# A change to a kernel

A Trainium2 kernel in raw Bass. Each change is traced through the code before it is run; then its result is given, and at the end why.

## The inputs

The reference program's inputs, by name, type and shape:

~~~text
x: float32 [1, 256, 256]
ctx_1024: float32 [1, 4096, 256]
fside_BxSxS2_0: float32 [1, 256, 4096]
mask_BxSxS2_ik1: int32 [1, 256, 4096]
mask_Bx1xS2_bf1: bool [1, 1, 4096]
L0_xattn_wq_k: float32 [256, 256]
L0_xattn_wq_b: float32 [256]
L0_xattn_wk_k: float32 [256, 256]
L0_xattn_wk_b: float32 [256]
L0_xattn_wv_k: float32 [256, 256]
L0_xattn_wv_b: float32 [256]
L0_xattn_wo_k: float32 [256, 256]
L0_xattn_wo_b: float32 [256]
L0_attn_Wq: float32 [256, 256]
L0_attn_Wk: float32 [256, 256]
L0_attn_Wv: float32 [256, 256]
L0_attn_Wo: float32 [256, 256]
L0_ffn_router_w: float32 [256, 8]
L0_ffn_router_b: float32 [8]
L0_ffn_expert_w: float32 [8, 256, 256]
L0_ffn_expert_b: float32 [8, 256]
L1_xattn_wq_kernel: float32 [256, 256]
L1_xattn_wq_bias: float32 [256]
L1_xattn_wk_kernel: float32 [256, 256]
L1_xattn_wk_bias: float32 [256]
L1_xattn_wv_kernel: float32 [256, 256]
L1_xattn_wv_bias: float32 [256]
L1_xattn_wo_kernel: float32 [256, 256]
L1_xattn_wo_bias: float32 [256]
L1_attn_g: float32 [1, 1, 256]
L1_attn_b: float32 [1, 1, 256]
L1_attn_w_qkv: float32 [256, 3072]
L1_attn_w_out: float32 [1024, 256]
L1_attn_b_out: float32 [256]
L1_ffn_Wg: float32 [8, 256]
L1_ffn_W1: float32 [8, 512, 256]
L1_ffn_W2: float32 [8, 256, 512]
L1_ffn_W3: float32 [8, 512, 256]
L2_xattn_Wk: float32 [256, 256]
L2_xattn_bk: float32 [256]
L2_xattn_Wv: float32 [256, 256]
L2_xattn_bv: float32 [256]
L2_xattn_Wq: float32 [256, 256]
L2_xattn_bq: float32 [256]
L2_xattn_Wo: float32 [256, 256]
L2_xattn_bo: float32 [256]
L2_attn_W1: float32 [256, 256]
L2_attn_b1: float32 [256]
L2_attn_W2: float32 [256, 256]
L2_attn_b2: float32 [256]
L2_attn_W3: float32 [256, 256]
L2_attn_b3: float32 [256]
L2_attn_W4: float32 [256, 256]
L2_attn_b4: float32 [256]
L2_ffn_Wg: float32 [8, 256, 256]
L2_ffn_Wu: float32 [8, 256, 256]
L2_ffn_Wd: float32 [8, 256, 256]
L2_ffn_Wr: float32 [256, 8]
L2_ffn_temperature: float32 [1]
L3_xattn_Wq: float32 [256, 256]
L3_xattn_bq: float32 [256]
L3_xattn_Wk: float32 [256, 256]
L3_xattn_bk: float32 [256]
L3_xattn_Wv: float32 [256, 256]
L3_xattn_bv: float32 [256]
L3_xattn_Wo: float32 [256, 256]
L3_xattn_bo: float32 [256]
L3_attn_gamma: float32 [256]
L3_attn_beta: float32 [256]
L3_attn_Wg: float32 [256, 256]
L3_attn_bg: float32 [256]
L3_attn_Wc: float32 [256, 256]
L3_attn_bc: float32 [256]
L3_ffn_w1: float32 [256, 1024]
L3_ffn_b1: float32 [1024]
L3_ffn_w2: float32 [1024, 256]
L3_ffn_b2: float32 [256]
~~~

## The kernel

This version passes the check below. Parts that the changes do not touch are left out, as marked.

~~~python
import math
from contextlib import ExitStack
import concourse.bass as bass
from concourse import mybir
F32 = mybir.dt.float32
BF16 = mybir.dt.bfloat16
F16 = mybir.dt.float16
I32 = mybir.dt.int32
U32 = mybir.dt.uint32
U8 = mybir.dt.uint8
ALU = mybir.AluOpType
ACT = mybir.ActivationFunctionType
AX = mybir.AxisListType
P = 128
D = 256
NT = 256
QT = NT // P
# ... lines 18 to 20 left out
H = 16
HD = D // H
# ... lines 23 to 25 left out
GROUP = 4
NGROUP = KT // GROUP
UNROLL = 4
Q_SCALE = float(HD) ** -0.5
# ... lines 30 to 40 left out
R_MAX = 2 * HD
R_MASK = R_MAX + 3
R_LOW = R_MASK + 1
R_ALL = R_LOW + HD
HIGH, LOW = 0, 1
K_PIECES = [(half, part, half * HROWS + row) for part, row in ((HIGH, 0), (HIGH, HD), (LOW, R_LOW)) for half in range(HALVES)]
Q_PIECES = [(slice(0, 2 * HD), half * HROWS) for half in range(HALVES)] + \
           [(slice(0, HD), half * HROWS + R_LOW) for half in range(HALVES)]
# ... lines 49 to 63 left out
def key_tile(i):
    g, j = i // GROUP, i % GROUP
    return HKEYS // P * (j // 2) + 2 * GROUP_AT.index(g) + j % 2
def chunk_keys(j):
    n = NCHUNK // HALVES
# ... lines 69 to 75 stand in the diff
        ctx.callback(self.clear)
    def clear(self):
        for sem in self.made.values():
            self.nc.sync.sem_clear(sem)
            self.nc.release_semaphore(sem)
# ... lines 81 to 105 left out
        self.S = S
# ... lines 107 to 144 left out
def norm_dve(c, dve, S, src, dst, n=0):
# ... lines 146 to 156 left out
def norm_pool(c, pool, S, n=0):
    pool.wait_ge(S("norm_var"), n + 1)
    pool.tensor_tensor(c.rstd[:, :], c.var[:, :], c.minus_half[:, :], ALU.pow).then_inc(S("norm_rstd"), 1)
def turn_pe(c, pe, S, src, bank, name):
    for ct in range(CT):
        for t in range(QT):
            ins = pe.transpose(c.ps[:, bank, ct * NT + t * P:ct * NT + (t + 1) * P],
                               src[:, t, ct * P:(ct + 1) * P], c.ident[:, :])
    ins.then_inc(S(name), 1)
def keep_warm(c, pe, n, bank=7):
    for _ in range(n):
        pe.matmul(c.ps[:, bank, :], c.identb[:, :], c.idle[:, :], start=True, stop=True)
# ... lines 169 to 176 left out
def add_stream_dve(c, dve, S, bank):
    dve.tensor_tensor(c.x[:, :, :], c.ps[:, bank, :].rearrange("p (t d) -> p t d", t=QT), c.x[:, :, :],
                      ALU.add).then_inc(S("x_added"), 1)
    dve.wait_ge(S("x_added"), 1)
class Operands:
    def __init__(self, c, ctx):
        self.c = c
        self.kop = ctx.enter_context(c.nc.sbuf_tensor("kop", [P, UNROLL, HKEYS], F16))
        self.vraw = ctx.enter_context(c.nc.sbuf_tensor("vraw", [P, UNROLL, KT * HD], F32))
        self.S = Sems(c.nc, ctx, "ops")
    def load_piece(self, eng, l, h, piece):
        u = h % UNROLL
        if piece < len(K_PIECES):
            half, part, at = K_PIECES[piece]
            eng.dma_start(self.kop[at:at + HD, u, :],
                          self.c.kparts[l, part, HD * h:HD * (h + 1), half * HKEYS:(half + 1) * HKEYS])\
# ... lines 193 to 207 left out
class QueryParts:
# ... lines 209 to 239 left out
    def high_of(self, act, S, whole):
        for mt in range(CT):
            act.wait_ge(S("q_whole"), mt + 1)
            act.activation(self.half(self.qp[:, HIGH, :], mt), self.half(whole, mt), ACT.Copy).then_inc(S("q_part0"), 1)
# ... lines 244 to 258 left out
def project_context(c):
# ... lines 260 to 266 left out
    AHEAD = 3
# ... lines 268 to 270 left out
    SUM_AT = 6 * GROUP
# ... lines 272 to 281 left out
    with ExitStack() as ctx:
        S = Sems(nc, ctx, "kv")
        sb = lambda name, shape, dt: ctx.enter_context(nc.sbuf_tensor(name, shape, dt))
        vst = sb("vst", [P, VSLOTS, H, VB, HD], F32)
# ... lines 286 to 334 left out
        kept = c.att[:, :, :]
        @block.sync
        def _(sp):
# ... lines 338 to 357 left out
            for l in range(LAYERS):
                for n in range(NK):
# ... lines 360 to 382 left out
                    if l == 2 and n == FIND_AT + 11:
                        sp.wait_ge(S("blind_stored"), 16 * QT)
                        sp.dma_start(blind, c.blind_row.rearrange("n o -> o n").to_broadcast((P, NT))).then_inc(S("blind_loaded"), 16)
# ... lines 386 to 396 left out
        def _(pe):
# ... lines 398 to 435 left out
            for k in range(KT):
                if k == SUM_AT:
# ... lines 438 to 459 left out
        def _(act):
# ... lines 461 to 474 left out
            def weight_high(name, l):
                act.activation(w_parts[name][:, l, HIGH, :, :], w32[name][:, l, :, :], ACT.Copy,
                               scale=w_scale[name][:, l:l + 1]).then_inc(S(f"{name}_high"), 1)
            def context_high(j):
                act.activation(ctxp[:, HIGH, :, chunk_cols(j)], ctx32[:, :, chunk_cols(j)], ACT.Copy,
# ... lines 480 to 488 left out
            act.dma_start(bv[:, :, :].rearrange("p l n -> p (l n)"),
                          c.a["bv4"].rearrange("(o l) n -> o (l n)", o=1).to_broadcast((P, LAYERS * D))).then_inc(S("bv_loaded"), 16)
# ... lines 491 to 505 left out
            for j in range(2 * AHEAD):
                context_high(j)
            act.wait_ge(S("bk_scaled"), 1)
            for u, (l, n) in enumerate(units):
                if u == EARLY:
                    act.wait_ge(S("x_turned"), 1)
                    act.activation(c.xT[:, :, :], c.ps[:, X_BANK, :].rearrange("p (t n) -> p t n", t=CT), ACT.Copy)\
# ... lines 513 to 518 left out
                if u < NCHUNK - 2 * AHEAD:
                    context_high(2 * AHEAD + u)
# ... lines 521 to 528 left out
        def _(dve):
# ... lines 530 to 568 left out
            def set_scales():
# ... lines 570 to 583 left out
                by_layer = lambda a: a[:, :].unsqueeze(2).to_broadcast((P, LAYERS, CT))
# ... lines 585 to 596 left out
            stage_values(0, 0, SUM_AT)
            find_bounds()
            stage_values(0, SUM_AT, 2)
            set_scales()
            stage_values(0, SUM_AT + 2, KT - SUM_AT - 2)
# ... lines 602 to 605 left out
            for j in range(AHEAD):
# ... lines 607 to 619 left out
            def mask_factors(n):
# ... lines 621 to 627 left out
                if n % 2 == 0:
                    if i > 0:
                        dve.wait_ge(S("g_masked"), i)
                    dve.scalar_tensor_tensor(out=kept, in0=c.neg_k[:, two, :], scalar=0.0,
                                             in1=blind.unsqueeze(1).to_broadcast((P, 2, NT)), op0=ALU.is_equal, op1=ALU.add)\
# ... lines 633 to 636 left out
            for l in range(LAYERS):
                for n in range(NK):
# ... lines 639 to 648 left out
                    if l == 0 and n % 2 == 1 and AHEAD + n // 2 < NCHUNK:
                        context_low(AHEAD + n // 2)
# ... lines 651 to 657 left out
        def _(pool):
# ... lines 659 to 676 left out
            pool.tensor_tensor(root[:, :], base[:, :], exponents[:, :], ALU.pow).then_inc(S("root"), 1)
# ... lines 678 to 682 left out
            for n in range(LAYERS * PIECES):
# ... lines 684 to 694 left out
                if n == CLEAR_AT:
# ... lines 696 to 700 left out
                    pool.tensor_tensor(c.qop[:, :, :], c.qop[:, :, :], sighted[:, :].unsqueeze(1).to_broadcast((P, H, NT)), ALU.mult)\
                        .then_inc(S("sighted"), 1)
def fill_constants(c, pool, S):
# ... lines 704 to 713 left out
    pool.memset(c.den16[:, HD:HD + 1], 1.0).then_inc(S("later_placed"), 1)
# ... lines 715 to 720 left out
def queries(c, l, ctx):
    S = Sems(c.nc, ctx, f"q{l}")
    sb = lambda name, shape, dt: ctx.enter_context(c.nc.sbuf_tensor(f"{name}_q{l}", shape, dt))
# ... lines 724 to 730 left out
    stage = Stage(S)
    stage.blind = blind
    @stage.vector
# ... lines 734 to 744 left out
    @stage.gpsimd
# ... lines 746 to 749 left out
    @stage.tensor
# ... lines 751 to 761 left out
    @stage.scalar
    def _(act):
        act.activation(warm[:, :], c.ones[:, 0:1], ACT.Exp).then_inc(S("table"), 1)
        act.wait_ge(S("x_turned"), 1)
        act.activation(c.xT[:, :, :], c.ps[:, 0, :].rearrange("p (t n) -> p t n", t=CT), ACT.Copy)\
# ... lines 767 to 772 left out
    @stage.sync
    def _(sp):
# ... lines 775 to 777 left out
        if l == KEYED:
            sp.wait_ge(S("unit_row_set"), 1)
            for half in range(HALVES):
                at = half * HROWS + R_MASK
                sp.dma_start(c.qop[at:at + 1, :, :], unit_row[:, :].unsqueeze(1).to_broadcast((1, H, NT)))\
                  .then_inc(S("mask_placed"), 16)
        q.store(sp, S)
        q.load_half(sp, S, 0)
        q.load_rest(sp, S)
    return stage
def attend(c, l, by_query, weighted, ctx, asked, load_next):
    nc = c.nc
# ... lines 790 to 802 stand in the diff
    vop = sb("vop", [P, 2, KT, 32], F32)
    prob = sb("prob", [P, NP, GROUP * NT], F32)
    used = sb("used", [P, NP, GROUP * NT], F32) if weighted else prob
    best = sb("best", [P, 2, SC], F32)
    nmax = sb("nmax", [P, 2, QT], F32)
    mrest = sb("mrest", [P, 2, 2, QT], F32)
# ... lines 809 to 814 stand in the diff
        part = sb("part", [P, 4, QT, NGROUP // 2], F32)
        scale = sb("scale", [P, 4, QT, NGROUP // 2], F32)
        product = sb("product", [P, QT, NGROUP // 2], F32)
        pairs = sb("pairs", [P, QT, NGROUP // 4], F32)
        others = sb("others", [P, 2, QT], F32)
        den = sb("den", [P, 2, QT], F32)
    warm = sb("warm", [P, 1], F32)
    stage = Stage(S)
    pair = lambda b: c.ps[:, b:b + 2, :].rearrange("p b n -> p (b n)")
    first_banks = [pair(0), pair(3), pair(5)]
    last_first = [max(n for n in range(FIRST) if n % 3 == r) for r in range(3)]
    st_order = sorted((1, 2), key=lambda r: last_first[r])
# ... lines 827 to 832 stand in the diff
    @stage.sync
    def _(sp):
        sp.dma_start(c.bo[:, :], c.a["bo4"][l:l + 1, :].to_broadcast((P, D))).then_inc(S("bias"), 16)
        sp.dma_start(c.wo[:, :, :], c.a["wo4"][l, :, :].rearrange("(t p) n -> p t n", p=P)).then_inc(S("wo"), 16)
        if l + 1 < LAYERS:
            if asked is not None:
# ... lines 839 to 850 left out
    @stage.tensor
    def _(pe):
# ... lines 853 to 856 left out
        def ring_bank():
            i = slots.next()
            if i >= RING:
                pe.wait_ge(S("s_read"), i - RING + 1)
            elif i < 2:
                pe.wait_ge(S("first_read"), last_first[0] + 1)
            return c.ps[:, i % RING, :]
# ... lines 864 to 870 left out
        def by_keys(h, g):
# ... lines 872 to 874 left out
            elif (n - 2) % NGROUP in SHIELD:
# ... lines 876 to 880 left out
            for j in (0, 2, 1, 3):
                half, at = divmod(key_tile(g * GROUP + j) * P, HKEYS)
                rows = half_rows(half)
                added = by_query and g not in SHIELD and g not in own
# ... lines 885 to 898 left out
        def values(n):
# ... lines 900 to 902 left out
            elif weighted:
                pe.wait_ge(S("weighted"), len(own) * h + own.index(g) + 1)
            elif g in SHIELD:
# ... lines 906 to 908 left out
            for j in range(GROUP):
                ins = pe.matmul(sums_out[32 * j:32 * j + 32, :], vop[:, h % 2, g * GROUP + j, :],
                                used[:, n % NP, j * NT:(j + 1) * NT], start=(g == 0 and not weighted),
                                stop=(g == NGROUP - 1), skip_group_check=True)
            ins.then_inc(S("pv_psum"), 1)
        def some_values(groups):
            for n in groups:
                if n % NGROUP == 0:
                    h = n // NGROUP
                    pe.wait_ge(S("v_filled"), h + 1)
                    if h + 1 < H:
# ... lines 920 to 925 stand in the diff
                values(n)
        def turn_max(h):
            pe.wait_ge(S("max_split"), h + 1)
            if h > 1:
                pe.wait_ge(S("sums_read"), h - 1)
            for t in range(QT):
                ins = pe.matmul(turn_out[:, t * P:(t + 1) * P], mpart[:, h % 2, t, :], c.identh[:, :],
# ... lines 933 to 944 stand in the diff
            pe.wait_ge(asked.S("mask_placed"), 16 * HALVES)
        for n in range(FIRST):
            if 2 * n % SC == 0:
                loaded(2 * n // SC)
            if n >= 3:
# ... lines 950 to 955 left out
        for h in range(H):
            at, g, n = SC * h + AHEAD, 0, NGROUP * h - LAG
            for step in ORDER:
                if step == "C":
                    if at < SC * H:
                        if at % SC == 0:
                            loaded(at // SC)
                        by_queries(ring_bank(), at).then_inc(S("s_psum"), 1)
                    at += 1
                elif step == "K":
                    by_keys(h, g)
                    g += 1
                elif step in "Vv":
                    many = 2 if step == "V" else 1
# ... lines 970 to 972 left out
                elif step == "T" and h + 1 < H:
                    turn_max(h + 1)
                elif step == "F" and h > 0:
                    fold(h - 1)
        for n in range(NGROUP * H - LAG, NGROUP * H, 2):
            some_values((n, n + 1))
# ... lines 979 to 984 stand in the diff
            act.wait_ge(S("max_turned"), h + 1)
            for half in range(HALVES):
                rows = slice(half * HROWS + R_MAX, half * HROWS + R_MASK)
                act.activation(qop[rows, h, :], turn_out[rows, :], ACT.Copy).then_inc(S("max_set"), 1)
# ... lines 989 to 994 stand in the diff
            if h >= 4 and t == 0 and j == own[0]:
                act.wait_ge(S("gathered"), h - 3)
            act.activation(lowered, lowered, ACT.Exp, scale=-1.0, bias=best[:, h % 2, at:at + 1],
                           accum_out=part[:, h % 4, t, own.index(j):own.index(j) + 1]).then_inc(S("summed"), 1)
        def find_scale(h):
# ... lines 1000 to 1004 left out
        if weighted:
# ... lines 1006 to 1015 left out
        for h in range(H):
            at, g = SC * h + AHEAD, 0
            for step in ORDER:
                if step == "C":
                    last = at - 1
                    if last in slot_of and last % NCHUNK in own:
                        act.wait_ge(S("s_read"), slot_of[last] + 1)
                        hh, chunk = last // SC, last % SC
                        sum_part(hh, chunk // NCHUNK, chunk % NCHUNK, below[:, last // 2 % 2, :], chunk)
# ... lines 1025 to 1031 stand in the diff
                n = NGROUP * h + g
                act.wait_ge(S("st_psum"), n + 1)
                if n >= NP:
                    act.wait_ge(S("pv_psum"), n - NP + 1)
                if g in SHIELD:
                    act.activation(prob[:, n % NP, :], st_bank(n), ACT.Relu, scale=-1.0).then_inc(S("bounded"), 1)
                    act.wait_ge(S("bounded"), shields(n) + 1)
                    act.activation(prob[:, n % NP, :], prob[:, n % NP, :], ACT.Exp, scale=-1.0 / SCORE_UNIT).then_inc(S("exp_done"), 1)
                else:
                    act.activation(prob[:, n % NP, :], st_bank(n), ACT.Exp, scale=1.0 / SCORE_UNIT).then_inc(S("exp_done"), 1)
                if g == SUM_AT and h > 0:
                    read_sums(h - 1)
                if g == SUM_AT and weighted and h + 1 < H:
# ... lines 1045 to 1050 stand in the diff
    def _(dve):
        slots, weighs = Count(), Count()
        def chunk_max(out, bank, t, j, width, k, sem, lowered=None):
            if weighted:
                dve.tensor_tensor_reduce(out=dump[:, 0, 0:width] if lowered is None else lowered, in0=bank,
                                         in1=c.neg_q[:, t, j * CHUNK:j * CHUNK + width], scale=-1.0 / SCORE_UNIT, scalar=3.0e38,
                                         op0=ALU.add, op1=ALU.min, accum_out=out).then_inc(sem, 1)
            elif by_query:
                dve.tensor_tensor_reduce(out=dump[:, k % 2, 0:width], in0=bank,
                                         in1=c.neg_q[:, t, j * CHUNK:j * CHUNK + width], scale=1.0, scalar=-3.0e38,
                                         op0=ALU.add, op1=ALU.max, accum_out=out).then_inc(sem, 1)
            else:
                dve.tensor_reduce(out, bank, AX.X, ALU.max).then_inc(sem, 1)
        def row_max(h):
            if h > 1:
                dve.wait_ge(S("max_split"), h - 1)
            dve.tensor_reduce(nmax[:, h % 2, :], best[:, h % 2, :].rearrange("p (t j) -> p t j", t=QT), AX.X,
                              ALU.min if weighted else ALU.max, negate=not weighted).then_inc(S("max_found"), 1)
        def weigh(n):
# ... lines 1070 to 1073 left out
            dve.scalar_tensor_tensor(out=used[:, n % NP, :], in0=prob[:, n % NP, :], scalar=1.0,
                                     in1=c.gT[:, g * GROUP:(g + 1) * GROUP, :].rearrange("p k q -> p (k q)"),
                                     op0=ALU.min, op1=ALU.mult).then_inc(S("weighted"), 1)
        def normalise(h):
            i = slots.next()
            folded = c.ps[:, i % RING, 0:QT * 32].rearrange("p (t e) -> p t e", t=QT)
            dve.wait_ge(S("s_psum"), i + 1)
            if weighted:
                dve.wait_ge(S("gathered"), h + 1)
# ... lines 1083 to 1089 stand in the diff
        dve.memset(best[:, :, :], 3.0e38 if weighted else -3.0e38).then_inc(S("best_set"), 1)
        dve.wait_ge(S("best_set"), 1)
        for n in range(FIRST):
            h, chunk = 2 * n // SC, 2 * n % SC
            dve.wait_ge(S("first_psum"), n + 1)
            if by_query and n >= 2:
                dve.wait_ge(S("first_read"), n - 1)
            if weighted and n >= NP:
                dve.wait_ge(S("summed"), n - NP + 1)
            chunk_max(best[:, h, chunk:chunk + 1], first_banks[n % 3], chunk // NCHUNK, chunk % NCHUNK, 2 * CHUNK, n,
                      S("first_read"), used[:, n % NP, :] if weighted else None)
# ... lines 1101 to 1104 left out
        for h in range(H):
            at = SC * h + AHEAD
            for step in ORDER:
                if step == "C":
                    if at < SC * H:
                        k = slots.next()
                        chunk = at % SC
                        dve.wait_ge(S("s_psum"), k + 1)
                        if by_query and k >= 2:
                            dve.wait_ge(S("s_read"), k - 1)
                        lowered = None
                        if weighted and chunk == 0:
                            dve.wait_ge(S("scaled"), QT * (at // SC - 1))
                        if chunk % NCHUNK in own:
                            lowered = below[:, at // 2 % 2, :]
                            if at >= AHEAD + 4:
# ... lines 1121 to 1123 left out
                        if chunk == SC - 1:
                            dve.wait_ge(S("s_read"), k + 1)
                            row_max(at // SC)
                    at += 1
                elif step == "W":
# ... lines 1129 to 1135 stand in the diff
        normalise(H - 1)
    @stage.gpsimd
    def _(pool):
        step = Chain(pool, S("max_step"))
        def split(h):
# ... lines 1141 to 1144 left out
            wide = lambda a: a.unsqueeze(2).to_broadcast((P, QT, HALVES))
            found, rest = mrest[:, 0, h % 2, :], mrest[:, 1, h % 2, :]
            part = lambda i: both[:, :, :, R_MAX + i]
            step(pool.tensor_scalar(found, nmax[:, h % 2, :], (SCORE_UNIT if weighted else 1.0) / MAX_UNIT, None, ALU.mult))
            step(pool.tensor_copy(part(0), wide(found)))
            step(pool.tensor_tensor(rest, found, part(0)[:, :, 0], ALU.subtract))
            step(pool.tensor_copy(part(1), wide(rest)))
            pool.tensor_tensor(part(2), wide(rest), part(1), ALU.subtract).then_inc(S("max_split"), 1)
        def fill(h):
# ... lines 1154 to 1157 left out
            pool.tensor_copy(vop[:, h % 2, :, 0:HD], vraw[:, u, :].rearrange("p (k e) -> p k e", e=HD))\
                .then_inc(S("v_filled"), 1)
        def weigh(h, g):
            n = NGROUP * h + g
            pool.wait_ge(S("exp_done"), n + 1)
            if n > 0:
                pool.wait_ge(S("weighted"), n // 2)
            if n >= NP:
                pool.wait_ge(S("pv_psum"), n - NP + 1)
# ... lines 1167 to 1172 stand in the diff
            if h > 1:
                pool.wait_ge(S("den_added"), h - 1)
            gather_step(pool.tensor_tensor(product[:, :, :], part[:, h % 4, :, :], scale[:, h % 4, :, :], ALU.mult))
            gather_step(pool.tensor_tensor(pairs[:, :, :], product[:, :, 0:2], product[:, :, 2:4], ALU.add))
            pool.tensor_tensor(others[:, h % 2, :], pairs[:, :, 0], pairs[:, :, 1], ALU.add).then_inc(S("gathered"), 1)
        seen = lambda g: c.neg_k[:, g * GROUP:(g + 1) * GROUP, :]
        def find_seen(i, g):
            pool.tensor_scalar(seen(g), seen(g), 0.0, None, ALU.is_equal).then_inc(S("seen_found"), 1)
            pool.wait_ge(S("seen_found"), 2 * i + 1)
            pool.tensor_tensor(seen(g), seen(g), asked.blind[:, :].unsqueeze(1).to_broadcast((P, GROUP, NT)), ALU.add)\
# ... lines 1183 to 1187 left out
                pool.wait_ge(S("seen_found"), 2 * len(SHIELD))
            pool.tensor_tensor(prob[:, n % NP, :], prob[:, n % NP, :], seen(g).rearrange("p k q -> p (k q)"), ALU.mult)\
                .then_inc(S("shielded"), 1)
        pool.memset(mpart[:, :, :, :], 0.0).then_inc(S("cleared"), 1)
        pool.memset(vop[:, :, :, HD:32], 0.0).then_inc(S("cleared"), 1)
# ... lines 1193 to 1198 stand in the diff
            for i, g in enumerate(SHIELD):
                find_seen(i, g)
        split(0)
        fill(1)
        pool.wait_ge(S("bias"), 16)
        if asked is not None:
            pool.wait_ge(asked.S("norm_done"), QT)
        pool.tensor_tensor(c.x[:, :, :], c.x[:, :, :], c.bo[:, :].unsqueeze(1).to_broadcast((P, QT, D)), ALU.add)\
# ... lines 1207 to 1212 left out
        for h in range(H):
# ... lines 1214 to 1219 left out
            for i, g in enumerate(SHARED):
                weigh(h, g)
                if i == 0 and 0 < h < H - 1:
                    fill(h + 1)
                if i == 1:
# ... lines 1225 to 1230 stand in the diff
def project_out(c, l, ctx, attended):
    S = Sems(c.nc, ctx, f"o{l}")
    stage = Stage(S)
# ... lines 1234 to 1239 stand in the diff
        by_tokens_pe(c, pe, [c.ps[:, 1, t * D:(t + 1) * D] for t in range(QT)], c.xT, c.wo[:, :, :],
                     None).then_inc(S("out_psum"), 1)
    @stage.scalar
    def _(act):
        act.wait_ge(S("att_turned"), 1)
        act.activation(c.xT[:, :, :], c.ps[:, 0, :].rearrange("p (t n) -> p t n", t=CT), ACT.Copy)\
           .then_inc(S("attT_ready"), 1)
    @stage.vector
    def _(dve):
        dve.wait_ge(S("out_psum"), 1)
        dve.wait_ge(attended.S("bias_added"), 1)
        add_stream_dve(c, dve, S, 1)
    return stage
def turn_act(c, act, S, bank=0, n=0):
    act.wait_ge(S("turned"), n + 1)
    act.activation(c.xT[:, :, :], c.ps[:, bank, :].rearrange("p (t n) -> p t n", t=CT), ACT.Copy)\
       .then_inc(S("xT_ready"), 1)
def halves(c, bank):
    return [c.ps[:, bank, t * D:(t + 1) * D] for t in range(QT)]
# ... lines 1259 to 1262 left out
        ins = pe.matmul(out, w(ct), srcT[:, ct, :], start=(ct == 0 and bias is None), stop=(ct == n_ct - 1))
# ... lines 1264 to 1269 left out
        self.S = Sems(c.nc, ctx, "taylor_w")
        sb = lambda name, shape: ctx.enter_context(c.nc.sbuf_tensor(f"t_{name}", shape, F32))
# ... lines 1272 to 1278 left out
def taylor(c, weights):
    nc = c.nc
    G = H // 4
    with ExitStack() as ctx:
        S = Sems(nc, ctx, "taylor")
        sb = lambda name, shape, dt: ctx.enter_context(nc.sbuf_tensor(f"t_{name}", shape, dt))
# ... lines 1285 to 1297 left out
        def _(pool):
            norm_pool(c, pool, S)
            pool.memset(vop[:, :, :, HD:32], 0.0).then_inc(S("vop_zero"), 1)
            pool.wait_ge(S("vop_zero"), 1)
            pool.memset(vop[:, :, :, HD:HD + 1], 1.0).then_inc(S("vop_ones"), 1)
        @block.tensor
        def _(pe):
# ... lines 1305 to 1310 left out
            for w, bank, name in ((wq, 1, "q_psum"), (wk, 3, "k_psum")):
                for m in range(G):
                    ins = by_channels_pe(c, pe, c.ps[:, bank + m // 2, (m % 2) * NT:(m % 2 + 1) * NT],
# ... lines 1314 to 1318 left out
            def scores(g):
                for j in range(4):
# ... lines 1321 to 1323 left out
                    rows = slice(32 * j, 32 * j + HD)
                    pe.matmul(c.ps[:, 1 + j, 0:NT], kT[rows, g, 0:P], qT[rows, g, :], start=True, stop=True)
                    pe.matmul(c.ps[:, 1 + j, NT:NT + P], kT[rows, g, P:NT], qT[rows, g, P:NT],
                              start=True, stop=True).then_inc(S("s_psum"), 1)
            def values(g):
                if g >= 2:
                    pe.wait_ge(S("acc_read"), g - 1)
                for j in range(4):
                    n = 4 * g + j
                    pe.wait_ge(S("weighted"), n + 1)
# ... lines 1334 to 1355 left out
            turn_pe(c, pe, S, c.att, 0, "turned")
            pe.wait_ge(S("xT_ready"), 2)
            by_tokens_pe(c, pe, halves(c, 1), c.xT, wo, None).then_inc(S("out_psum"), 1)
        def sums(act, g):
# ... lines 1360 to 1362 left out
            act.activation(acc[:, g % 2, :], c.ps[:, 6 + g % 2, 0:NT], ACT.Copy).then_inc(S("acc_read"), 1)
        @block.scalar
        def _(act):
# ... lines 1366 to 1369 left out
            act.activation(vop[:, :, :, 0:HD].rearrange("p t h e -> p (t h) e"),
                           c.ps[:, 5, :].rearrange("p (n e) -> p n e", e=HD), ACT.Copy).then_inc(S("v_ready"), 1)
            for g in range(G):
                for j in range(4):
                    n = 4 * g + j
                    act.wait_ge(S("s_psum"), n + 1)
                    if n >= 4:
                        act.wait_ge(S("weighted"), n - 3)
# ... lines 1378 to 1384 left out
        def _(dve):
# ... lines 1386 to 1389 left out
            def normalise(g):
                dve.wait_ge(S("turned_back"), g + 1)
                folded = c.ps[:, 5, 0:QT * P].rearrange("p (t j e) -> p t j e", t=QT, j=4)
                link(dve.tensor_scalar(den[:, :, :], folded[:, :, :, HD], 1e-12, None, ALU.add))
                link(dve.reciprocal(den[:, :, :], den[:, :, :]))
                dve.tensor_tensor(c.att[:, :, 64 * g:64 * g + 64].rearrange("p t (j e) -> p t j e", j=4),
                                  folded[:, :, :, 0:HD], den[:, :, :].unsqueeze(3).to_broadcast((P, QT, 4, HD)),
                                  ALU.mult).then_inc(S("normalised"), 1)
            for g in range(G):
                for j in range(4):
# ... lines 1400 to 1403 left out
                    dve.scalar_tensor_tensor(out=weight[:, n % 8, :], in0=square[:, j, :], scalar=1.0,
                                             in1=c.tri[:, :], op0=ALU.add, op1=ALU.mult).then_inc(S("weighted"), 1)
# ... lines 1406 to 1411 left out
class FirstExpertWeights:
    def __init__(self, c, ctx):
        self.c = c
        self.S = Sems(c.nc, ctx, "first_w")
        sb = lambda name, shape: ctx.enter_context(c.nc.sbuf_tensor(f"f_{name}", shape, F32))
# ... lines 1417 to 1420 left out
    def load(self, sp):
        a = self.c.a
        sp.dma_start(self.router[:, :, :], tiles(a["f_router"])).then_inc(self.S("router"), 16)
        sp.dma_start(self.router_b[:, :], a["f_router_b"].to_broadcast((P, E))).then_inc(self.S("router_b"), 16)
# ... lines 1425 to 1427 left out
def first_expert(c, weights):
    nc = c.nc
    TURN_SHARE, ADD_BIAS = 3, 5
    with ExitStack() as ctx:
        S = Sems(nc, ctx, "first")
        sb = lambda name, shape, dt: ctx.enter_context(nc.sbuf_tensor(f"f_{name}", shape, dt))
# ... lines 1434 to 1475 left out
        def _(act):
# ... lines 1477 to 1482 left out
            act.activation(shareT[:, :], c.ps[0:E, 6, 0:NT], ACT.Copy).then_inc(S("shareT_ready"), 1)
        @block.vector
        def _(dve):
            norm_dve(c, dve, S, c.x, c.xn)
            link = Chain(dve, S("step"))
            dve.wait_ge(S("logits"), 1)
            dve.wait_ge(weights.S("router_b"), 16)
            link(dve.tensor_tensor(logits[:, :, :], c.ps[:, 1, 0:QT * E].rearrange("p (t e) -> p t e", t=QT),
                                   weights.router_b[:, :].unsqueeze(1).to_broadcast((P, QT, E)), ALU.add))
# ... lines 1492 to 1515 left out
def norm_twice_dve(c, dve, S):
# ... lines 1517 to 1525 left out
    for t in range(QT):
        dve.tensor_scalar(c.att[:, t, :], c.x[:, t, :], c.moments[:, t, 0:1], c.rstd[:, t:t + 1],
                          ALU.subtract, ALU.mult).then_inc(S("norm_done"), 1)
def turn_scaled_act(c, act, S, scales, gb, bank=0):
    act.wait_ge(S("turned"), 1)
    act.wait_ge(scales, 16)
    for ct in range(CT):
        act.activation(c.xT[:, ct, :], c.ps[:, bank, ct * NT:(ct + 1) * NT], ACT.Identity, scale=gb[:, 0, ct:ct + 1],
                       bias=gb[:, 1, ct:ct + 1]).then_inc(S("xT_ready"), 1)
def add_bias_pool(c, pool, S, bias):
    pool.wait_ge(S("bias_loaded"), 16)
    pool.wait_ge(S("norm_done"), QT)
    pool.tensor_tensor(c.x[:, :, :], c.x[:, :, :], bias[:, :].unsqueeze(1).to_broadcast((P, QT, D)), ALU.add)\
# ... lines 1539 to 1543 left out
        self.S = Sems(c.nc, ctx, "frames_w")
# ... lines 1545 to 1555 left out
def frames(c, weights, load_next):
# ... lines 1557 to 1561 left out
    with ExitStack() as ctx:
        S = Sems(nc, ctx, "frames")
        sb = lambda name, shape, dt: ctx.enter_context(nc.sbuf_tensor(f"m_{name}", shape, dt))
# ... lines 1565 to 1575 left out
        rden = sb("rden", [P, 4, QT], F32)
# ... lines 1577 to 1587 left out
        def _(sp):
            sp.dma_start(bo[:, :], c.a["m_bo"].to_broadcast((P, D))).then_inc(S("bias_loaded"), 16)
# ... lines 1590 to 1593 left out
            for half in range(HALVES):
                at = half * HROWS + R_MASK
                sp.dma_start(c.ops.kop[at:at + 1, :, :], neg_row[0:1, half * HKEYS:(half + 1) * HKEYS].unsqueeze(1)
                             .to_broadcast((1, UNROLL, HKEYS))).then_inc(S("mask_placed"), 16)
            sp.wait_ge(S("mask_placed"), 16 * HALVES)
        @block.gpsimd
        def _(pool):
# ... lines 1601 to 1610 left out
            for m in range(M):
                pool.wait_ge(S("inverted"), m + 1)
                if m >= 2:
                    pool.wait_ge(S("p_turned"), 2 * (m - 1))
                for h in heads(m):
                    for t in range(QT):
                        pool.tensor_scalar(pn[:, h % 4, cols[t]], p[:, h % 4, cols[t]], rden[:, h % 4, t:t + 1], 1.0,
                                           ALU.mult, ALU.mult).then_inc(S("p_scaled"), 1)
        @block.tensor
        def _(pe):
            keep_warm(c, pe, NORM_FILL)
            pe.wait_ge(S("norm_done"), QT)
            turn_pe(c, pe, S, c.att, 0, "turned")
# ... lines 1624 to 1634 left out
            def scores(m):
                if m >= 2:
                    pe.wait_ge(S("s_read"), 4 * (m - 1))
                for t, keys in ((0, slice(0, P)), (1, slice(0, NT))):
                    for h in heads(m):
# ... lines 1640 to 1642 left out
                        if t == 1:
                            ins.then_inc(S("s_psum"), 1)
# ... lines 1645 to 1695 left out
        def _(act):
            turn_scaled_act(c, act, S, weights.S("scales"), gb)
            def take_projected(n):
                act.wait_ge(S("qk_psum"), n + 1)
                k, m = n // (M // 2), 2 * (n % (M // 2))
                act.activation((qT, kT)[k][:, m:m + 2, :], c.ps[:, 1 + n % 4, :].rearrange("p (m n) -> p m n", n=NT),
                               ACT.Copy, scale=(DH ** -0.5, 1.0)[k]).then_inc(S("qk_read"), 1)
# ... lines 1703 to 1710 left out
            def take_turned(m):
# ... lines 1712 to 1715 left out
                act.activation(pT[:, h % 4, :], c.ps[:, 3, 0:3 * P], ACT.Copy).then_inc(S("pT_even"), 1)
            def take_out(m):
                act.wait_ge(S("pv_psum"), m + 1)
                act.activation(oT[:, m, :], c.ps[:, 5 + m % 2, 0:NT], ACT.Copy).then_inc(S("o_read"), 1)
# ... lines 1720 to 1729 left out
        def _(dve):
# ... lines 1731 to 1735 left out
            def tops(m):
                dve.wait_ge(S("s_psum"), 2 * (m + 1))
# ... lines 1738 to 1747 left out
            def divide(m):
                dve.wait_ge(S("exp_done"), 4 * (m + 1))
                if m >= 2:
                    dve.wait_ge(S("p_scaled"), 4 * (m - 1))
                dve.reciprocal(rden[:, two(m), :], total[:, two(m), :]).then_inc(S("inverted"), 1)
# ... lines 1753 to 1763 left out
            divide(0)
            take_value(2)
            take_value(3)
            for m in range(TURN, M + TURN):
                if m < M:
                    tops(m)
                if m - 1 < M:
                    divide(m - 1)
# ... lines 1772 to 1775 left out
def scale_norm_dve(c, dve, S, gb):
    dve.wait_ge(S("norm_done"), 2 * QT)
    dve.wait_ge(S("scales"), 32)
    for t in range(QT):
        dve.tensor_tensor(c.att[:, t, :], c.att[:, t, :], gb[:, 0, :], ALU.mult).then_inc(S("scaled"), 1)
    dve.wait_ge(S("scaled"), QT)
    for t in range(QT):
        dve.tensor_tensor(c.att[:, t, :], c.att[:, t, :], gb[:, 1, :], ALU.add).then_inc(S("scaled"), 1)
def experts_pe(c, pe, S, weights, HT):
    HB = HT // 2
    def up(e):
        pe.wait_ge(weights.S(f"up{e}"), 32)
        for b in range(HB):
# ... lines 1789 to 1791 left out
            for w, bank, name in ((weights.w1, 1, "gate_psum"), (weights.w3, 3, "up_psum")):
                for i in range(2):
                    m = 2 * b + i
                    ins = by_channels_pe(c, pe, c.ps[:, bank + n % 2, i * NT:(i + 1) * NT],
# ... lines 1796 to 1846 left out
        self.S = Sems(c.nc, ctx, "choose")
        sb = lambda name, shape, dt: ctx.enter_context(c.nc.sbuf_tensor(f"e_{name}", shape, dt))
# ... lines 1849 to 1859 left out
def experts_choose(c, weights):
    nc = c.nc
    w1, S = weights.w1, weights.S
# ... lines 1863 to 1869 left out
    with ExitStack() as ctx:
        sb = lambda name, shape, dt: ctx.enter_context(nc.sbuf_tensor(f"e_{name}", shape, dt))
# ... lines 1872 to 1881 left out
        rden = sb("rden", [E, 1], F32)
# ... lines 1883 to 1914 left out
        def _(pe):
# ... lines 1916 to 1952 left out
            for g in range(G):
                pe.wait_ge(S(f"up{g}"), 32)
                for w, bank, name in ((w1, 4, "gate_psum"), (w3, 6, "up_psum")):
                    for ct in range(CT):
                        for i in range(EG):
                            e = g * EG + i
                            ins = pe.matmul(c.ps[32 * i:32 * i + 32, bank + g, :], chosen[:, ct, e * PLACES:(e + 1) * PLACES],
# ... lines 1960 to 1982 left out
        def _(act):
# ... lines 1984 to 1987 left out
            act.activation(chosen[:, :, :], c.ps[:, 3, :].rearrange("p (t n) -> p t n", t=CT), ACT.Copy)\
               .then_inc(S("chosen_ready"), 1)
            act.wait_ge(S("shares_turned"), 1)
            act.activation(spread[:, :, :, :], c.ps[:, 0, :].rearrange("p (g t n) -> p g t n", g=G, t=QT), ACT.Copy)\
# ... lines 1992 to 1995 left out
            for g in range(G):
                act.wait_ge(S("hid_turned"), g + 1)
                act.activation(hidT[:, g, :, :], c.ps[:, 1 + g, :].rearrange("p (m n) -> p m n", m=HT), ACT.Copy)\
                   .then_inc(S("hidT_ready"), 1)
            for g in range(G):
                act.wait_ge(S("down_psum"), g + 1)
                act.activation(result[:, g, :], c.ps[:, 6 + g, 0:D], ACT.Copy).then_inc(S("result_ready"), 1)
        @block.vector
        def _(dve):
            by_place = lambda a: a.unsqueeze(3).to_broadcast((P, QT, E, PLACES))
            two = lambda bank: c.ps[:, bank, 0:QT * E].rearrange("p (t e) -> p t e", t=QT)
            norm_dve(c, dve, S, c.x, c.xn)
            link = Chain(dve, S("step"))
# ... lines 2009 to 2024 left out
            link(dve.reciprocal(rden[:, :], total[:, :]))
            dve.tensor_scalar(share_e[:, :], taken_ex[:, :], rden[:, :], None, ALU.mult).then_inc(S("share_found"), 1)
            dve.wait_ge(S("counted"), 1)
            dve.wait_ge(S("place"), 1)
            link(dve.tensor_tensor(here[:, :, :, :], by_place(two(1)),
                                   place[:, :].unsqueeze(1).unsqueeze(1).to_broadcast((P, QT, E, PLACES)), ALU.is_equal))
# ... lines 2031 to 2042 left out
class PlainWeights:
    def __init__(self, c, ctx):
        self.c = c
        self.S = Sems(c.nc, ctx, "plain_w")
        sb = lambda name, shape: ctx.enter_context(c.nc.sbuf_tensor(f"s_{name}", shape, F32))
# ... lines 2048 to 2051 left out
    def load(self, sp):
        a = self.c.a
        sp.dma_start(self.bqk[:, :, :], a["s_bqk"]).then_inc(self.S("bqk"), 16)
        sp.dma_start(self.bv[:, :], a["s_bv"].to_broadcast((P, D))).then_inc(self.S("bv"), 16)
        sp.dma_start(self.bo[:, :], a["s_bo"].to_broadcast((P, D))).then_inc(self.S("bias_loaded"), 16)
        for k in range(4):
            sp.dma_start(self.w[:, k, :, :], tiles(a["s_w"][k, :, :])).then_inc(self.S("weights"), 16)
def plain_attention(c, weights):
    nc = c.nc
    SCALE = D ** -0.5
    with ExitStack() as ctx:
        S = Sems(nc, ctx, "plain")
        sb = lambda name, shape, dt: ctx.enter_context(nc.sbuf_tensor(f"s_{name}", shape, dt))
# ... lines 2065 to 2080 left out
        def _(pool):
# ... lines 2082 to 2086 left out
            pool.tensor_tensor(c.x[:, :, :], c.x[:, :, :], weights.bo[:, :].unsqueeze(1).to_broadcast((P, QT, D)), ALU.add)\
                .then_inc(S("bias_added"), 1)
        @block.tensor
        def _(pe):
# ... lines 2091 to 2106 left out
            ins.then_inc(S("s_psum"), 1)
# ... lines 2108 to 2120 left out
        def _(act):
# ... lines 2122 to 2133 left out
            act.activation(pT[:, :, :], c.ps[:, 1, :].rearrange("p (m n) -> p m n", n=NT), ACT.Copy)\
               .then_inc(S("pT_ready"), 1)
            act.wait_ge(S("o_psum"), 1)
            act.activation(oT[:, :, :], c.ps[:, 2, :].rearrange("p (m n) -> p m n", n=NT), ACT.Copy)\
               .then_inc(S("oT_ready"), 1)
        @block.vector
        def _(dve):
# ... lines 2141 to 2147 left out
            dve.tensor_tensor(v[:, :, :], c.ps[:, 5, :].rearrange("p (t d) -> p t d", t=QT),
                              weights.bv[:, :].unsqueeze(1).to_broadcast((P, QT, D)), ALU.add).then_inc(S("v_ready"), 1)
            dve.wait_ge(S("s_psum"), 1)
# ... lines 2151 to 2153 left out
            link = Chain(dve, S("step"))
# ... lines 2155 to 2160 left out
class ZoneWeights:
# ... lines 2162 to 2164 left out
        self.S = Sems(c.nc, ctx, "zone_w")
        sb = lambda name, shape: ctx.enter_context(c.nc.sbuf_tensor(f"z_{name}", shape, F32))
# ... lines 2167 to 2171 left out
    def load(self, sp):
        sp.dma_start(self.router[:, :, :], tiles(self.c.a["z_router"])).then_inc(self.S("router"), 16)
        sp.dma_start(self.temp[:, :], self.c.a["z_temp"].to_broadcast((P, 1))).then_inc(self.S("router"), 16)
        load_experts(self.c, sp, self.S, "z", self.w1, self.w3, self.w2)
def zone_experts(c, weights):
# ... lines 2177 to 2180 left out
    with ExitStack() as ctx:
        S = Sems(nc, ctx, "zone")
        sb = lambda name, shape, dt: ctx.enter_context(nc.sbuf_tensor(f"z_{name}", shape, dt))
# ... lines 2184 to 2222 left out
        def _(dve):
# ... lines 2224 to 2226 left out
            link = Chain(dve, S("step"))
            wide = lambda a: a.unsqueeze(2).to_broadcast((P, QT, E))
# ... lines 2229 to 2261 left out
class LastWeights:
# ... lines 2263 to 2265 left out
        self.S = Sems(c.nc, ctx, "last_w")
        sb = lambda name, shape: ctx.enter_context(c.nc.sbuf_tensor(name, shape, F32))
# ... lines 2268 to 2274 left out
    def load(self, sp):
        a, S = self.c.a, self.S
# ... lines 2277 to 2281 left out
        sp.dma_start(self.b2[:, :], a["g_b2"].to_broadcast((P, D))).then_inc(S("b2"), 16)
        sp.dma_start(self.w1[:, :, :], tiles(a["g_w1"])).then_inc(S("w1"), 16)
        sp.dma_start(self.w2[:, :, :], tiles(a["g_w2"])).then_inc(S("w2"), 16)
def recurrence(c, weights):
    nc = c.nc
    with ExitStack() as ctx:
        S = Sems(nc, ctx, "gru")
        sb = lambda name, shape, dt: ctx.enter_context(nc.sbuf_tensor(f"r_{name}", shape, dt))
# ... lines 2290 to 2299 left out
        def _(pool):
            pool.wait_ge(S("norm_var"), 2)
            pool.tensor_tensor(rstd[:, :, :], var[:, :, :], c.minus_half[:, :].unsqueeze(1).to_broadcast((P, 2, QT)), ALU.pow)\
                .then_inc(S("norm_rstd"), 1)
        @block.tensor
        def _(pe):
            keep_warm(c, pe, NORM_FILL)
            pe.wait_ge(S("norm_done"), QT)
            turn_pe(c, pe, S, c.att, 0, "turned")
# ... lines 2309 to 2332 left out
        def _(dve):
# ... lines 2334 to 2343 left out
            for t in range(QT):
                dve.tensor_scalar(c.att[:, t, :], c.x[:, t, :], c.moments[:, t, 0:1], rstd[:, 1, t:t + 1],
# ... lines 2346 to 2366 left out
def feed_forward(c, weights):
    nc = c.nc
    HT = weights.HIDDEN // P
    with ExitStack() as ctx:
        S = Sems(nc, ctx, "ffn")
        sb = lambda name, shape, dt: ctx.enter_context(nc.sbuf_tensor(f"g_{name}", shape, dt))
# ... lines 2373 to 2377 left out
        def _(pool):
# ... lines 2379 to 2381 left out
            pool.tensor_tensor(c.x[:, :, :], c.x[:, :, :], weights.b2[:, :].unsqueeze(1).to_broadcast((P, QT, D)), ALU.add)\
# ... lines 2383 to 2413 left out
def program(nc, a, out, steps=None):
    ctx = ExitStack()
    with ctx:
        c = Core()
        c.nc, c.a = nc, a
        sb = lambda name, shape, dt: ctx.enter_context(nc.sbuf_tensor(name, shape, dt))
        c.ps = ctx.enter_context(nc.psum_tensor("ps", [P, 8, 512], F32))
# ... lines 2421 to 2423 left out
        c.att = sb("att", [P, QT, D], F32)
# ... lines 2425 to 2445 left out
        c.qparts = nc.dram_tensor("qparts", (PARTS * HD, H, NT), F16).ap()
# ... lines 2447 to 2487 left out
def cross(c, l, by_query, weighted, load_next=None):
    with ExitStack() as ctx:
# ... lines 2490 to 2492 left out
        attended = attend(c, l, by_query, weighted, ctx, asked, load_next)
        added = project_out(c, l, ctx, attended)
        run_in_turn(c.nc, asked or Stage(None), attended, added)
# ... lines 2496 to 2498 left out
        S = Sems(nc, ctx, "end")
# ... lines 2500 to 2516 left out
def lay_out(inputs, np):
# ... lines 2518 to 2526 left out
    turned_heads = lambda a: np.ascontiguousarray(a.reshape(*a.shape[:-1], H, HD).swapaxes(-1, -2).reshape(a.shape))
# ... lines 2528 to 2539 left out
    for w in "qk":
        spaced = np.zeros((D, H, 32), np.float32)
        spaced[:, :, :HD] = i[f"L0_attn_W{w}"].T.reshape(D, H, HD)
# ... lines 2543 to 2571 left out
~~~

## The check

Each version is built for the chip and then run in the instruction-level simulator with its race detector on. The run must end, and the outputs must be finite and agree with the reference within bounds. A version can fail by a data race, a semaphore race, a deadlock, NaN or inf, wrong values, a read of memory that it has not written, or a refusal by the build. The simulator fills memory that was never written with NaN and refuses most reads of bytes that still belong to an earlier tile. The race detector takes semaphore waits and drains, with what follows from them, as order. Queue order serves between TensorE's matmuls and transposes, except in the row-tile case below; on another engine it does not order a compute instruction's write after an earlier compute instruction's read, whatever the distance. It also counts as data races, when nothing orders them, two engines on one PSUM bank and 32-partition quadrant, reads included; two matmuls from different row tiles of one tiling mode into one bank and quadrant; and two Pool instructions in which different Q7 cores both read or both write the same 16 partitions, the cores being counted from each operand's start partition. A wait on an engine's compute instruction covers its earlier compute instructions. Most reads of SBUF or PSUM bytes last written under another tensor's name are refused, padding included.

## Change 1, to the kernel above

~~~diff
--- before.py
+++ after.py
@@ -69,7 +69,7 @@
     return (j + j // n) % HALVES, j % n * CHUNK
 WEIGHTED_ORDER = "WK CCK C V C T C WK CCK C V F C WKK CCC V C KK W CCC V".replace(" ", "")
 MASKED_ORDER = "CCKKCCV CCKKCCCV CKKCF CTKCCV KCCV".replace(" ", "")
-PLAIN_ORDER = "CCKKCCV CKCKCCV KCKCF CCTCKKCV CCV".replace(" ", "")
+PLAIN_ORDER = "CCKKCV CKCCKCV CKCCFTKCCKCV CKCCV".replace(" ", "")
 class Sems:
     def __init__(self, nc, ctx, prefix):
         self.nc, self.prefix, self.made = nc, prefix, {}
@@ -790,13 +790,14 @@
     SC = QT * NCHUNK
     LAG = 2 if weighted else 4
     NP = 2 * LAG
-    AHEAD = 32 if weighted else 24
+    AHEAD = 32 if weighted else 24 if by_query else 26
     FIRST = AHEAD // 2
     ORDER = WEIGHTED_ORDER if weighted else MASKED_ORDER if by_query else PLAIN_ORDER
-    SUM_AT, TURN_AT = (1, 1) if weighted else (3, 4) if by_query else (3, 5)
+    SUM_AT, TURN_AT = (1, 1) if weighted else (3, 4) if by_query else (3, 4)
     SHIELD = (1, 5) if l == SHIELDED else ()
     SHARED = (0, 2, 4, 6) if weighted else ()
     RING = 3
+    aside = lambda h: not by_query and h < H - 1
     ops, kop, qop, vraw = c.ops, c.ops.kop, c.qop, c.ops.vraw
     S = Sems(nc, ctx, f"att{l}")
     sb = lambda name, shape, dt: ctx.enter_context(nc.sbuf_tensor(f"{name}_a{l}", shape, dt))
@@ -809,6 +810,8 @@
     mpart = sb("mpart", [P, 2, QT, P], F16)
     acc = sb("acc", [P, 2, NT], F32)
     rden = sb("rden", [P, 2, QT], F32)
+    folded_sums = None if by_query else sb("folded_sums", [P, 2, QT, 32], F32)
+    minus_one = None if by_query else sb("minus_one", [P, QT], F32)
     dump = sb("dump", [P, 1, CHUNK] if weighted else [P, 2, 2 * CHUNK], BF16) if by_query else None
     if weighted:
         below = sb("below", [P, 2, CHUNK], F32)
@@ -827,6 +830,7 @@
     st_bank = lambda n: first_banks[st_order[n % 2]]
     sums_out = c.ps[:, 7, 0:NT]
     turn_out = c.ps[:, 7, NT:2 * NT]
+    fold_out = c.ps[:, 7, 0:QT * 32]
     own = [g for g in range(NGROUP) if weighted and g not in SHARED]
     summed = lambda h, t, j: FIRST + SC // 2 * (h - 2) + len(own) * t + own.index(j) + 1
     shields = lambda n: len(SHIELD) * (n // NGROUP) + SHIELD.index(n % NGROUP)
@@ -920,6 +924,8 @@
                         pe.wait_ge(S("max_set"), HALVES * (h + 2))
                     if h > 0:
                         pe.wait_ge(S("sums_read"), h)
+                    if h > 0 and aside(h - 1):
+                        pe.wait_ge(S("fold_read"), h)
                 if weighted and n % NGROUP not in own:
                     sums(n)
             for n in groups:
@@ -933,12 +939,12 @@
                                 start=True, stop=True)
             ins.then_inc(S("max_turned"), 1)
         def fold(h):
-            bank = ring_bank()
+            bank = fold_out if aside(h) else ring_bank()
             pe.wait_ge(S("sums_read"), h + 1)
             for t in range(QT):
                 ins = pe.matmul(bank[:, t * 32:(t + 1) * 32], acc[:, h % 2, t * P:(t + 1) * P], c.fold[:, :],
                                 start=True, stop=True)
-            ins.then_inc(S("s_psum"), 1)
+            ins.then_inc(S("folded" if aside(h) else "s_psum"), 1)
         if asked is not None:
             pe.wait_ge(asked.S("rows_cleared"), 16 * HALVES)
         if l == KEYED:
@@ -979,6 +985,7 @@
         fold(H - 1)
         keep_warm(c, pe, FOLD_FILL, 3)
         stage.reads = slots.n
+        stage.divided = 0 if by_query else H - 1
     @stage.scalar
     def _(act):
         def place_max(h):
@@ -989,6 +996,12 @@
         def read_sums(h):
             act.wait_ge(S("pv_psum"), NGROUP * (h + 1))
             act.activation(acc[:, h % 2, :], sums_out, ACT.Copy).then_inc(S("sums_read"), 1)
+        def read_fold(h):
+            act.wait_ge(S("folded"), h + 1)
+            if h > 1:
+                act.wait_ge(S("divided"), h - 1)
+            act.activation(folded_sums[:, h % 2, :, :], fold_out.rearrange("p (t e) -> p t e", t=QT), ACT.Copy)\
+               .then_inc(S("fold_read"), 1)
         if asked is None:
             act.activation(warm[:, :], c.ones[:, 0:1], ACT.Exp).then_inc(S("table"), 1)
         def sum_part(h, t, j, lowered, at):
@@ -1025,7 +1038,7 @@
                     if at < SC * H:
                         slot_of[at] = slots.next()
                     at += 1
-                if step == "F" and h > 0:
+                if step == "F" and h > 0 and not aside(h - 1):
                     slots.next()
                 if step != "K":
                     continue
@@ -1045,6 +1058,8 @@
                     find_scale(h + 1)
                 if g == TURN_AT and h + 1 < H:
                     place_max(h + 1)
+                if g == TURN_AT and h > 0 and aside(h - 1):
+                    read_fold(h - 1)
                 g += 1
         read_sums(H - 1)
     @stage.vector
@@ -1083,7 +1098,7 @@
                 dve.tensor_tensor(den[:, h % 2, :], folded[:, :, HD], others[:, h % 2, :], ALU.add).then_inc(S("den_added"), 1)
                 dve.wait_ge(S("den_added"), h + 1)
             dve.reciprocal(rden[:, h % 2, :], den[:, h % 2, :] if weighted else folded[:, :, HD]).then_inc(S("den_inverted"), 1)
-            dve.wait_ge(S("den_inverted"), h + 1)
+            dve.wait_ge(S("den_inverted"), h + 1 if by_query else 1)
             dve.tensor_tensor(c.att[:, :, HD * h:HD * (h + 1)], folded[:, :, 0:HD],
                               rden[:, h % 2, :].unsqueeze(2).to_broadcast((P, QT, HD)), ALU.mult)\
                .then_inc(S("s_read"), 1)
@@ -1129,7 +1144,7 @@
                     k = weighs.next()
                     if k > 0:
                         weigh(NGROUP * ((k - 1) // len(own)) + own[(k - 1) % len(own)])
-                elif step == "F" and h > 0:
+                elif step == "F" and h > 0 and not aside(h - 1):
                     normalise(h - 1)
         if weighted:
             weigh(NGROUP * (H - 1) + own[-1])
@@ -1167,6 +1182,12 @@
             pool.tensor_tensor(used[:, n % NP, :], prob[:, n % NP, :],
                                c.gT[:, g * GROUP:(g + 1) * GROUP, :].rearrange("p k q -> p (k q)"), ALU.mult)\
                 .then_inc(S("weighted_pool"), 1)
+        def divide(h):
+            pool.wait_ge(S("fold_read"), h + 1)
+            pool.tensor_tensor(rden[:, h % 2, :], folded_sums[:, h % 2, :, HD], minus_one[:, :], ALU.pow).then_inc(S("inverted"), 1)
+            pool.wait_ge(S("inverted"), h + 1)
+            pool.tensor_tensor(c.att[:, :, HD * h:HD * (h + 1)], folded_sums[:, h % 2, :, 0:HD],
+                               rden[:, h % 2, :].unsqueeze(2).to_broadcast((P, QT, HD)), ALU.mult).then_inc(S("divided"), 1)
         gather_step = Chain(pool, S("gather_step"))
         def gather(h):
             pool.wait_ge(S("scaled"), QT * (h + 1))
@@ -1193,6 +1214,9 @@
         pool.wait_ge(S("cleared"), 2)
         pool.memset(vop[:, :, :, HD:HD + 1], 0.0 if weighted else 1.0).then_inc(S("cleared"), 1)
         pool.wait_ge(S("cleared"), 3)
+        if not by_query:
+            pool.memset(minus_one[:, :], -1.0).then_inc(S("cleared"), 1)
+            pool.wait_ge(S("cleared"), 4)
         fill(0)
         if l == SHIELDED:
             pool.wait_ge(asked.S("blind_found"), 1)
@@ -1225,6 +1249,8 @@
                     gather(h)
             if not SHARED and 0 < h < H - 1:
                 fill(h + 1)
+            if h > 0 and aside(h - 1):
+                divide(h - 1)
             for g in SHIELD[2:]:
                 shield(h, g)
     return stage
@@ -1234,6 +1260,8 @@
     @stage.tensor
     def _(pe):
         pe.wait_ge(attended.S("s_read"), attended.reads)
+        if attended.divided:
+            pe.wait_ge(attended.S("divided"), attended.divided)
         turn_pe(c, pe, S, c.att, 0, "att_turned")
         pe.wait_ge(S("attT_ready"), 1)
         pe.wait_ge(attended.S("wo"), 16)
~~~

### Trace

1. The hunks, in order.
   - `PLAIN_ORDER`: new step string.
   - Constants: plain `AHEAD` 24 to 26 (`FIRST` 13), `TURN_AT` 5 to 4, new predicate `aside(h)`.
   - Buffers: `folded_sums` [P,2,QT,32] and `minus_one` [P,QT], plain only.
   - `fold_out`: bank 7, columns 0 to 63.
   - PE: `some_values` also waits on `fold_read`; `fold` uses bank 7 and `folded` when aside; the stage gets `divided`.
   - ACT: `read_fold`, its call at `TURN_AT`, and the slot count.
   - DVE: `den_inverted` wait of 1 for plain; `normalise` skipped when aside.
   - Pool: `divide`, the `minus_one` memset, the call of `divide(h - 1)`.
   - `project_out`: PE waits on `divided`.

2. Order string. `CCKKCV` has 3 C, 2 K, 1 V; `CKCCKCV` has 4, 2, 1; `CKCCFTKCCKCV` has 6, 3, 1; `CKCCV` has 3, 1, 1. The totals are 16 C, 8 K and 4 V. The old string totals 17, 8 and 4; with the new one each head still gets all its chunks, groups and value pairs.

3. First phase. `FIRST` = 13 gives n = 0..12 and chunks 0..25, the last two being chunks 8 and 9 of head 1. `last_first` becomes [12, 10, 11]; `st_order` stays (1, 2). Ring slots 0 and 1 wait for `first_read` 13, which covers n = 12 on banks 0 and 1. Can head 1's maximum arrive late for T? Main-loop chunks of trip 0 start at 26, so chunk 31 is the sixth C, while T follows the tenth. No cycle there.

4. Deadlock around F and T, middle trip h = 5. V2 follows the fourth K and supplies groups up to 39. ACT at g = 3 runs `read_sums(4)`, waiting for `pv_psum` 40. PE issues the fifth K, then `fold(4)` waiting for `sums_read` 5, then `turn_max(6)`. ACT at g = 4 exponentiates, places maximum 6, then waits for `folded` 5. V3 waits for `fold_read` 5, which that ACT call supplies. Every producer precedes its consumer. In trip 0 no fold is issued; in trip 15 T is absent and `read_fold(14)` needs only `folded` 15. These waits can all be met.

5. Bank 7. Does folding over `sums_out` destroy an open accumulation? The fold of h - 1 comes after V2, which closes that head, and after `sums_read`; V3 opens the next head with `start=(g == 0 and not weighted)`. The Trainium skill, on PSUM, says a first matmul clears bits but not data across the bank, so already completed turn data survives. Can ACT read bank 7 while PE writes? `place_max(h + 1)` waits for T, which follows the fold in PE order; `read_fold` comes behind it. V3 waits for `max_set` (when another head exists) and `fold_read`. `sums_read` covers ACT's earlier `place_max(h)`. This closes.

6. Slots. PE takes no ring slot for an aside fold, DVE calls no `normalise` for it, and ACT skips its `slots.next()`. Head 15 uses the ring on both PE and DVE. The only `den_inverted` increment in a plain layer is then the first, so a wait of 1 is exact.

7. Operands. Pool reads `folded_sums`, `minus_one` and `rden`, all SBUF; `fold_out` is read by ACT, which may read PSUM. `ALU.pow` on Pool already stands in `norm_pool`. `minus_one` is written and waited for through `cleared` 4. `folded_sums` is filled before `fold_read`. The growth is 520 bytes per partition.

8. `folded_sums` reuse: `read_fold(h)` waits for `divided` h - 1, hence for `divide(h - 2)`. For h = 14 the wait is 13, covering `divide(0)` to `divide(12)`. The half h % 2 is safe.

9. `rden` is now shared by two engines. Pool writes `rden[:, h % 2, :]` and reads it for the multiply, h = 0..14. DVE runs `normalise(H - 1)` with h = 15 and writes `rden[:, 1, :]` by `dve.reciprocal(rden[:, h % 2, :], ...)`. The last Pool user of half 1 is `divide(13)`. What orders DVE's write after it?

10. Backwards from that write: DVE waits for `s_psum` of fold 15. PE issued that fold after `sums_read` 16. ACT's `read_sums(15)` follows `read_fold(14)`, whose Pool wait is `divided` 13, reaching `divide(12)` only. `divided` 14 is the increment needed, and the only printed wait that reaches it is in `project_out`, on PE, after DVE has already signalled `s_read`.

11. Can another Pool signal cover it? `fill(15)` runs at h = 14, printed before `divide(13)` in the same trip, so `v_filled` 16 does not cover it. `fill` is barred at h = 15. The T step for head 15 needs its split in trip 14, also before `divide(13)`; DVE's own `row_max(15)` waits only for `max_split` 14. `gathered` belongs to the weighted case. Pool lines 1214 to 1219 are left out, but no printed plain-case wait in trip 15 asks Pool for a new split or fill; `inverted` is awaited by Pool alone. `fold_read` runs from ACT to Pool, the wrong direction.

12. The pair is therefore Pool's pow write and multiply read of `rden[:, 1, :]` for head 13, against DVE's reciprocal write for head 15. It is far apart in time, nearly a whole head, so values should be right, but distance is not order for the detector. Half 0 is not written by DVE in this layer.

13. `c.att`: Pool writes columns 0 to 239, DVE 240 to 255, disjoint. `project_out` waits for both `s_read` and `divided` 15 before turning it.

14. Weighing. The order string, bank 7 and the waits between PE and ACT hold up. The remaining fault is the unordered reuse of `rden` half 1 by DVE after Pool, present in every plain layer whatever the timing. Only an unseen Pool signal in the last trip could close it. The forecast is a data race.

Verdict before the run: it fails with a data race (chance of passing: 13 in 100).

### Result

The version failed with a data race.

~~~text
RaceCondition: Single-core race (core 0)
WRITE(rden_a2) without proper synchronization with prior op READ(rden_a2) which is Pool instruction #600, but this WRITE is only synchronized with Pool instructions through #598.
Prior Instruction I-17219 :  PL TensorTensor wait:S[att2_inverted]>=14 out=[dt.float32@att_set+208:[[512, 128], [256, 2], [1, 16]]] in=[dt.float32@folded_sums_a2_set+64:[[128, 128], [32, 2], [1, 16]], dt.float32@rden_a2_set+2:[[4, 128], [1, 2], [0, 16]]] op=AluOpType.mult  update:S[att2_divided]++1
Current Instruction I-16919 : DVE Reciprocal wait:S[att2_s_psum]>=231 out=[dt.float32@rden_a2_set+2:[[4, 128], [1, 2]]] in=[dt.float32@ps_set+1040:[[4096, 128], [32, 2]]]  update:S[att2_den_inverted]++1
~~~

## Trying a fix

Steps 9 to 12 found it: Pool #600, which waits for `att2_inverted` 14, is the multiply of `divide(13)`; the DVE write is head 15's reciprocal. #598 is likely `fill(15)`, covered through `v_filled` 16. DVE needs `divided` 14, H - 2, before `normalise(H - 1)`.

~~~diff
--- before.py
+++ after.py
@@ -1149,4 +1149,6 @@
         if weighted:
             weigh(NGROUP * (H - 1) + own[-1])
+        if not by_query:
+            dve.wait_ge(S("divided"), H - 2)
         normalise(H - 1)
     @stage.gpsimd
~~~

`divided` reaches 14 at the end of `divide(13)`, so the wait orders both its `pow` write and its multiply read before the DVE reciprocal. The later increment, from `divide(14)`, waits for `inverted` 15 and so follows the counted ones. No printed Pool work up to `divide(13)` needs the last `normalise`, so no cycle forms. Other uses of `rden` and `folded_sums` are covered by `divided`, `fold_read`, `inverted` and `den_inverted`. The remaining risk is a second fault hidden by the first, or wrong values. Chance of passing: 85 in 100.

The patched version passed the check.

The pass confirms that `divided` 14 closes the reported pair; the patched version was not run on a chip. It is a cure: the wait asks for exactly the `divide(13)` multiply and leaves every head's division but the last with Pool. It gives up only the last `normalise` running ahead of Pool. A separate reciprocal buffer for head 15 is another place to mend.

## Why change 1 failed

The rule, from the description of the check, is that a write by one engine after another engine's read needs a chain of waits, however far apart they are. In the passing kernel every `normalise` ran on DVE, and its `s_read` came back through the waits of `ring_bank` on PE.

The Trainium skill's architecture page calls unsynchronised access by independent engines a real hazard. A chip could therefore mix two heads' reciprocals if Pool lagged far enough; not run.

The trace in hindsight. The forecast was right. Steps 9 and 10 decided it: half 1 is shared, and the chain carries a count one too low. Two details are false. Step 4 says that `read_fold(14)` needs only `folded` 15, but it also waits for `divided` 13, as step 10 says; `divide(12)` supplies that, so no deadlock follows. Step 12 puts the pair nearly a whole head apart. `divide(13)` can start once `read_fold(13)` has run, at g = 4 of trip 14, and the last `normalise` follows all of trip 15, so the distance is about a head and a half. The forecast rests on neither. Step 11 rested partly on left-out Pool lines; the message's limit of #598 settles that no hidden signal covered `divide(13)`. Step 12's claim that values should be right was borne out only in the simulator and only with the added wait, and step 14's extension to every plain layer was not tested, since the message names only `att2`. That one wait sufficed fits what steps 2 to 8 concluded, that they found the order string, bank 7 and the slots sound.

To carry over. When most trips of a double-buffered step move to another engine and the last stays behind, trace the wait chain from the last trip's write back to the other engine's latest use of the same half, and compare the semaphore value it carries with the value needed.
